# Two more tables looked up by one-hot for the second half of the batch, with double-buffered h1 and a reordered step schedule

A Trainium2 kernel in raw Bass, reviewed for correctness before it was run.

## The reference

~~~python
import numpy as np
import jax
import jax.numpy as jnp
def _softmax(x, axis=-1):
    return jax.nn.softmax(x, axis=axis)
def _gelu(x):
    return jax.nn.gelu(x, approximate=True)
def _silu(x):
    return jax.nn.silu(x)
def _sigmoid(x):
    return jax.nn.sigmoid(x)
def _layernorm(x, axis=-1, eps=1e-05):
    m = jnp.mean(x, axis=axis, keepdims=True)
    v = jnp.var(x, axis=axis, keepdims=True)
    return (x - m) / jnp.sqrt(v + eps)
def _scatter_add(tgt, idx, src, axis=0):
    return tgt.at[idx].add(src)
def _segment_sum(src, seg, n):
    return jax.ops.segment_sum(src, seg, n)
kernel_name = 'mk_dlrm_tower_d1_rec_r8_40f16d'
def setup_inputs(seed: int=0):
    np.random.seed(seed)
    _w = jnp.asarray
    def _rec_inputs():
        import jax
        import jax.numpy as jnp
        _tk = jax.random.key(seed)
        ids = jnp.stack([jax.random.randint(jax.random.fold_in(_tk, 200 + f), (512,), 0, v, jnp.int32) for f, v in enumerate([1000, 12500, 1250, 1000, 125000, 1250, 12500, 1000, 1000, 1250, 1250, 12500, 1250, 1000, 12500, 1250, 1250, 1000, 12500, 1000, 1250, 1250, 12500, 1250, 12500, 12500])], axis=1)
        tbl_0 = 0.05 * jax.random.normal(jax.random.fold_in(_tk, 500 + 0), (1000, 128), jnp.float32)
        tbl_1 = 0.05 * jax.random.normal(jax.random.fold_in(_tk, 500 + 1), (12500, 128), jnp.float32)
        tbl_2 = 0.05 * jax.random.normal(jax.random.fold_in(_tk, 500 + 2), (1250, 128), jnp.float32)
        tbl_3 = 0.05 * jax.random.normal(jax.random.fold_in(_tk, 500 + 3), (1000, 128), jnp.float32)
        tbl_4 = 0.05 * jax.random.normal(jax.random.fold_in(_tk, 500 + 4), (125000, 128), jnp.float32)
        tbl_5 = 0.05 * jax.random.normal(jax.random.fold_in(_tk, 500 + 5), (1250, 128), jnp.float32)
        tbl_6 = 0.05 * jax.random.normal(jax.random.fold_in(_tk, 500 + 6), (12500, 128), jnp.float32)
        tbl_7 = 0.05 * jax.random.normal(jax.random.fold_in(_tk, 500 + 7), (1000, 128), jnp.float32)
        tbl_8 = 0.05 * jax.random.normal(jax.random.fold_in(_tk, 500 + 8), (1000, 128), jnp.float32)
        tbl_9 = 0.05 * jax.random.normal(jax.random.fold_in(_tk, 500 + 9), (1250, 128), jnp.float32)
        tbl_10 = 0.05 * jax.random.normal(jax.random.fold_in(_tk, 500 + 10), (1250, 128), jnp.float32)
        tbl_11 = 0.05 * jax.random.normal(jax.random.fold_in(_tk, 500 + 11), (12500, 128), jnp.float32)
        tbl_12 = 0.05 * jax.random.normal(jax.random.fold_in(_tk, 500 + 12), (1250, 128), jnp.float32)
        tbl_13 = 0.05 * jax.random.normal(jax.random.fold_in(_tk, 500 + 13), (1000, 128), jnp.float32)
        tbl_14 = 0.05 * jax.random.normal(jax.random.fold_in(_tk, 500 + 14), (12500, 128), jnp.float32)
        tbl_15 = 0.05 * jax.random.normal(jax.random.fold_in(_tk, 500 + 15), (1250, 128), jnp.float32)
        tbl_16 = 0.05 * jax.random.normal(jax.random.fold_in(_tk, 500 + 16), (1250, 128), jnp.float32)
        tbl_17 = 0.05 * jax.random.normal(jax.random.fold_in(_tk, 500 + 17), (1000, 128), jnp.float32)
        tbl_18 = 0.05 * jax.random.normal(jax.random.fold_in(_tk, 500 + 18), (12500, 128), jnp.float32)
        tbl_19 = 0.05 * jax.random.normal(jax.random.fold_in(_tk, 500 + 19), (1000, 128), jnp.float32)
        tbl_20 = 0.05 * jax.random.normal(jax.random.fold_in(_tk, 500 + 20), (1250, 128), jnp.float32)
        tbl_21 = 0.05 * jax.random.normal(jax.random.fold_in(_tk, 500 + 21), (1250, 128), jnp.float32)
        tbl_22 = 0.05 * jax.random.normal(jax.random.fold_in(_tk, 500 + 22), (12500, 128), jnp.float32)
        tbl_23 = 0.05 * jax.random.normal(jax.random.fold_in(_tk, 500 + 23), (1250, 128), jnp.float32)
        tbl_24 = 0.05 * jax.random.normal(jax.random.fold_in(_tk, 500 + 24), (12500, 128), jnp.float32)
        tbl_25 = 0.05 * jax.random.normal(jax.random.fold_in(_tk, 500 + 25), (12500, 128), jnp.float32)
        _rk = jax.random.fold_in(_tk, 7)
        r_dense_output = -0.000520686 + 1.00062 * jax.random.normal(jax.random.fold_in(_rk, 101), (512, 128), jnp.float32)
        W_top1 = 0.0405887 * jax.random.normal(jax.random.fold_in(_tk, 801), (607, 512), jnp.float32)
        W_top2 = 0.0441942 * jax.random.normal(jax.random.fold_in(_tk, 802), (512, 256), jnp.float32)
        W_top3 = 0.0625 * jax.random.normal(jax.random.fold_in(_tk, 803), (256, 1), jnp.float32)
        b_top1 = jnp.zeros((512,), jnp.float32)
        b_top2 = jnp.zeros((256,), jnp.float32)
        return (r_dense_output, ids, tbl_0, tbl_1, tbl_2, tbl_3, tbl_4, tbl_5, tbl_6, tbl_7, tbl_8, tbl_9, tbl_10, tbl_11, tbl_12, tbl_13, tbl_14, tbl_15, tbl_16, tbl_17, tbl_18, tbl_19, tbl_20, tbl_21, tbl_22, tbl_23, tbl_24, tbl_25, W_top1, b_top1, W_top2, b_top2, W_top3)
    r_dense_output, ids, tbl_0, tbl_1, tbl_2, tbl_3, tbl_4, tbl_5, tbl_6, tbl_7, tbl_8, tbl_9, tbl_10, tbl_11, tbl_12, tbl_13, tbl_14, tbl_15, tbl_16, tbl_17, tbl_18, tbl_19, tbl_20, tbl_21, tbl_22, tbl_23, tbl_24, tbl_25, W_top1, b_top1, W_top2, b_top2, W_top3 = _rec_inputs()
    def _L0_rec_setup():
        import jax, jax.numpy as jnp
        import numpy as np
        B, NUM_SPARSE, D = (2048, 26, 128)
        key = jax.random.key(seed)
        k1, k2 = jax.random.split(key)
        dense_output = jax.random.normal(k1, (B, D), dtype=jnp.float32)
        embeddings = jax.random.normal(k2, (B, NUM_SPARSE, D), dtype=jnp.float32)
        return {'dense_output': dense_output, 'embeddings': embeddings}
    _L0_rec_all = _L0_rec_setup()
    _L0_rec_in = {k: v for k, v in _L0_rec_all.items() if k in ()}
    del _L0_rec_all
    return {'r_dense_output': r_dense_output, 'ids': ids, 'tbl_0': tbl_0, 'tbl_1': tbl_1, 'tbl_2': tbl_2, 'tbl_3': tbl_3, 'tbl_4': tbl_4, 'tbl_5': tbl_5, 'tbl_6': tbl_6, 'tbl_7': tbl_7, 'tbl_8': tbl_8, 'tbl_9': tbl_9, 'tbl_10': tbl_10, 'tbl_11': tbl_11, 'tbl_12': tbl_12, 'tbl_13': tbl_13, 'tbl_14': tbl_14, 'tbl_15': tbl_15, 'tbl_16': tbl_16, 'tbl_17': tbl_17, 'tbl_18': tbl_18, 'tbl_19': tbl_19, 'tbl_20': tbl_20, 'tbl_21': tbl_21, 'tbl_22': tbl_22, 'tbl_23': tbl_23, 'tbl_24': tbl_24, 'tbl_25': tbl_25, 'W_top1': W_top1, 'b_top1': b_top1, 'W_top2': W_top2, 'b_top2': b_top2, 'W_top3': W_top3}
def reference(r_dense_output, ids, tbl_0, tbl_1, tbl_2, tbl_3, tbl_4, tbl_5, tbl_6, tbl_7, tbl_8, tbl_9, tbl_10, tbl_11, tbl_12, tbl_13, tbl_14, tbl_15, tbl_16, tbl_17, tbl_18, tbl_19, tbl_20, tbl_21, tbl_22, tbl_23, tbl_24, tbl_25, W_top1, b_top1, W_top2, b_top2, W_top3):
    import jax
    import jax.numpy as jnp
    def _L0_rec_ref(dense_output, embeddings):
        import jax, jax.numpy as jnp
        import numpy as np
        B, NUM_SPARSE, D = (2048, 26, 128)
        combined = jnp.concatenate([dense_output[:, None, :], embeddings], axis=1)
        interactions = jnp.einsum('bfd,bgd->bfg', combined, combined)
        F = combined.shape[1]
        iu, ju = jnp.triu_indices(F, k=1)
        interactions_flat = interactions[:, iu, ju]
        return jnp.concatenate([dense_output, interactions_flat], axis=1)
    e = jnp.stack([tbl_0[ids[:, 0]], tbl_1[ids[:, 1]], tbl_2[ids[:, 2]], tbl_3[ids[:, 3]], tbl_4[ids[:, 4]], tbl_5[ids[:, 5]], tbl_6[ids[:, 6]], tbl_7[ids[:, 7]], tbl_8[ids[:, 8]], tbl_9[ids[:, 9]], tbl_10[ids[:, 10]], tbl_11[ids[:, 11]], tbl_12[ids[:, 12]], tbl_13[ids[:, 13]], tbl_14[ids[:, 14]], tbl_15[ids[:, 15]], tbl_16[ids[:, 16]], tbl_17[ids[:, 17]], tbl_18[ids[:, 18]], tbl_19[ids[:, 19]], tbl_20[ids[:, 20]], tbl_21[ids[:, 21]], tbl_22[ids[:, 22]], tbl_23[ids[:, 23]], tbl_24[ids[:, 24]], tbl_25[ids[:, 25]]], axis=1)
    z = _L0_rec_ref(r_dense_output, e)
    z = z.reshape(z.shape[0], -1)
    h = jnp.concatenate([z, r_dense_output], axis=1)
    h = jnp.maximum(h @ W_top1 + b_top1, 0.0)
    h = jnp.maximum(h @ W_top2 + b_top2, 0.0)
    y = h @ W_top3
    return y
_drawn_inputs = setup_inputs
def setup_inputs(seed=0):
    import zlib
    import numpy as np
    out = dict(_drawn_inputs(seed))
    spreads = {'b_top1': (0.0, 0.1), 'b_top2': (0.0, 0.1)}
    factors = {}
    for name, (base, spread) in spreads.items():
        noise = np.random.default_rng([zlib.crc32(name.encode()), seed]).standard_normal(out[name].shape)
        drawn = base * np.exp(spread * noise) if base else spread * noise
        out[name] = jnp.asarray(drawn.astype(out[name].dtype))
    for name, factor in factors.items():
        out[name] = (out[name] * factor).astype(out[name].dtype)
    return out
~~~

## The kernel before

This version passed the check below.

~~~python
from contextlib import ExitStack
import concourse.bass as bass
from concourse import mybir
F32 = mybir.dt.float32
F32R = mybir.dt.float32r
BF16 = mybir.dt.bfloat16
I32 = mybir.dt.int32
ALU = mybir.AluOpType
ACT = mybir.ActivationFunctionType
P = 128
D = 128
BATCH = 512
TILES = BATCH // P
ROWS = [1000, 12500, 1250, 1000, 125000, 1250, 12500, 1000, 1000, 1250, 1250, 12500, 1250, 1000, 12500, 1250, 1250,
        1000, 12500, 1000, 1250, 1250, 12500, 1250, 12500, 12500]
TABLES = len(ROWS)
SLOTS = 32
USED = TABLES + 1
H1, H2 = 512, 256
ONEHOT = [0, 3, 7, 8, 13, 17, 19, 2]
GATHERED = [f for f in range(TABLES) if f not in ONEHOT]
NHOT = len(ONEHOT)
TP = 125
DEPTH = [ROWS[f] // TP for f in ONEHOT]
DEPTHS = (8, 10)
MAXDEPTH = max(DEPTHS)
BY_SCALAR = 1
HOT_BEFORE = [sum(d - BY_SCALAR for d in DEPTH[:j]) for j in range(NHOT + 1)]
SLOT_FEATURE = [0] + [1 + f for f in ONEHOT] + [1 + f for f in GATHERED]
QUAD = 4
ROW_UNITS = [range(q, min(q + QUAD, len(GATHERED))) for q in range(0, len(GATHERED), QUAD)]
NU = len(ROW_UNITS)
GROUPS = P // QUAD
CHUNK = 8
CHUNKS = GROUPS // CHUNK
PITCH = 128
GCOLS = USED - 1
PAIRS = USED * (USED - 1) // 2
KT = 3
KP = PAIRS // KT
WARM_UP = 16
RAW_RING, SPLIT_RING, IDS_RING, HOT_RING, X_RING = 3, 2, 3, 6, 4
def packed_blocks():
    half, b = 14, 7
    blocks = [((g0, 1, ng), (f0, 0, nf)) for g0, ng, f0, nf in
              [(half, USED - half, 0, half), (b, b, 0, b), (3 * b, USED - 3 * b, half, b)]]
    for r in range(1, b):
        m = sum(1 for i in range(4) if i * b + r < USED)
        blocks.append(((r, b, m), (0, b, r)))
    return blocks
def packed_pairs():
    return [(g0 + i * gs, f0 + i * fs + j)
            for (g0, gs, ng), (f0, fs, nf) in packed_blocks() for i in range(ng) for j in range(nf)]
def schedule():
    rows = [[("rows", t, u) for u in range(NU)] for t in range(TILES)]
    early = rows[0] + rows[1][:NHOT - 1 - NU]
    steps = [("hot", 0, 0)]
    for j in range(1, NHOT):
        steps += [("hot", j, 0), early[j - 1]]
    steps += rows[1][NHOT - 1 - NU:]
    for step in ("gram 0", "gram 1", "pairs 0", "l1 0", "pairs 1", "l2 0", "rows 2", "l1 1", "l3 0", "gram 2",
                 "l2 1", "pairs 2", "l3 1", "l1 2", "rows 3", "gram 3", "l2 2", "l3 2", "pairs 3", "l1 3", "l2 3",
                 "l3 3"):
        kind, t = step.split()
        steps += rows[int(t)] if kind == "rows" else [(kind, int(t), 0)]
    return steps
STEPS = schedule()
X_UNITS = [s for s in STEPS if s[0] in ("hot", "rows")]
X_INDEX = {s: n for n, s in enumerate(X_UNITS)}
BY_VECTOR = [n >= 2 * NHOT - 1 and n % 2 == 1 for n in range(len(X_UNITS))]
def copies(n, by_vector):
    return BY_VECTOR[:n].count(by_vector)
def units_before(step):
    before = STEPS[:STEPS.index(step)]
    return len([s for s in before if s in X_INDEX]), len([s for s in before if s[0] == "gram"])
def build(nc, gather_ids, hot_ids, consts, tables, dense_t, w_dense, w_dense2, w_pairs, b1, w2, b2, w3, out):
    with ExitStack() as ctx:
        def sb(name, shape, dt=F32):
            return ctx.enter_context(nc.sbuf_tensor(name, shape, dt))
        def psum(name, shape, dt=F32):
            return ctx.enter_context(nc.psum_tensor(name, shape, dt))
        def sem(name):
            return ctx.enter_context(nc.semaphore(name))
        idx = sb("idx", [P, TILES, len(GATHERED)], I32)
        ident_s = sb("ident", [P, P])
        ident = ident_s[:]
        numbers = sb("numbers", [TP, 4 * MAXDEPTH])
        row_number, minus_row_number = [
            {d: numbers[:, (i + s) * MAXDEPTH:(i + s + 1) * MAXDEPTH] for i, d in enumerate(DEPTHS)} for s in (0, 2)]
        rows = sb("rows", [P, TILES, len(GATHERED), D])
        raw = sb("raw", [TP, RAW_RING, MAXDEPTH, D])
        hi = sb("hi", [TP, SPLIT_RING, MAXDEPTH, D], F32R)
        lo = sb("lo", [TP, SPLIT_RING, MAXDEPTH, D], F32R)
        ids_b = sb("ids_b", [TP, IDS_RING, BATCH], I32)
        hot = sb("hot", [TP, HOT_RING, BATCH], F32R)
        hot_s = sb("hot_s", [TP, 2, BY_SCALAR, BATCH], F32R)
        distance = sb("distance", [TP, BATCH])
        zeros = sb("zeros", [P, BATCH // 2])
        dense = sb("dense", [P, BATCH])
        x_t = sb("x_t", [P, BATCH, SLOTS])
        prod = sb("prod", [P, 2, GCOLS, GROUPS])
        PW = 4 * 7 * (SLOTS + 1)
        prod_b = sb("prod_b", [P, PW])
        packed = sb("packed", [P, 2, PAIRS])
        z_t = sb("z_t", [P, KT, P])
        wd = sb("wd", [P, H1])
        wd2 = sb("wd2", [P, H1])
        wds = sb("wds", [P, H1])
        wp = sb("wp", [P, KT, H1])
        w2s = sb("w2s", [P, H1 // P, H2])
        w3s = sb("w3s", [P, H2 // P])
        b2s = sb("b2s", [P, H2 // P])
        h1 = sb("h1", [P, H1])
        h2 = sb("h2", [P, H2])
        y = sb("y", [1, BATCH])
        ps_g = [psum(f"ps_g{i}", [P, CHUNK, PITCH]) for i in range(2)]
        ps_x = [psum(f"ps_x{i}", [P, BATCH])[:] for i in range(2)]
        ps_x += [ps_g[0][:, i * (CHUNK // 2):(i + 1) * (CHUNK // 2), :].rearrange("p c n -> p (c n)") for i in range(2)]
        ps_l23 = psum("ps_l23", [P, 512])
        ps_l1 = psum("ps_l1", [P, H1])
        idx_in = sem("idx_in")
        numbers_in = sem("numbers_in")
        ident_in = sem("ident_in")
        raw_in = [sem(f"raw_in{i}") for i in range(RAW_RING)]
        ids_in = [sem(f"ids_in{i}") for i in range(IDS_RING)]
        dense_in = sem("dense_in")
        wd_in = sem("wd_in")
        wp_in = sem("wp_in")
        w2_in = sem("w2_in")
        rows_in = [[sem(f"rows_in{t}_{u}") for u in range(NU)] for t in range(TILES)]
        pad_set = sem("pad_set")
        dense_set = sem("dense_set")
        ones_set = sem("ones_set")
        wd_summed = sem("wd_summed")
        hi_ready = sem("hi_ready")
        lo_ready = sem("lo_ready")
        hot_ready = sem("hot_ready")
        hot_used = sem("hot_used")
        hot_s_ready = sem("hot_s_ready")
        distance_ready = sem("distance_ready")
        zeros_set = sem("zeros_set")
        x_ready = sem("x_ready")
        x_copied = {False: sem("x_copied_by_scalar"), True: sem("x_copied_by_vector")}
        gram_ready = sem("gram_ready")
        gram_copied = sem("gram_copied")
        turned = sem("turned")
        pairs_packed = sem("pairs_packed")
        pairs_turned = sem("pairs_turned")
        z_ready = sem("z_ready")
        l1_ready = sem("l1_ready")
        h1_ready = sem("h1_ready")
        l2_ready = sem("l2_ready")
        h2_ready = sem("h2_ready")
        l3_ready = sem("l3_ready")
        y_ready = sem("y_ready")
        out_done = sem("out_done")
        def x_places(unit):
            kind, a, u = unit
            bank = ps_x[X_INDEX[unit] % X_RING]
            if kind == "hot":
                return x_t[:, :, 1 + a], bank
            g = ROW_UNITS[u]
            return (x_t[:, a * P:(a + 1) * P, 1 + NHOT + g[0]:1 + NHOT + g[-1] + 1],
                    bank[:, 0:len(g) * P].rearrange("d (s b) -> d b s", b=P))
        NBLOCKS = len(packed_blocks())
        block = ctx.enter_context(nc.Block())
        @block.sync
        def _(sp):
            sp.dma_start(idx[:], gather_ids).then_inc(idx_in, 16)
            for j in range(NHOT):
                if j >= RAW_RING:
                    sp.wait_ge(lo_ready, j - RAW_RING + 1)
                sp.dma_start(raw[:, j % RAW_RING, 0:DEPTH[j], :],
                             tables[ONEHOT[j]].rearrange("(p k) d -> p k d", p=TP)).then_inc(raw_in[j % RAW_RING], 16)
                if j >= IDS_RING:
                    sp.wait_ge(hot_ready, HOT_BEFORE[j - IDS_RING + 1])
                    sp.wait_ge(hot_s_ready, BY_SCALAR * (j - IDS_RING + 1))
                sp.dma_start(ids_b[:, j % IDS_RING, :],
                             hot_ids[j:j + 1, :].to_broadcast([TP, BATCH])).then_inc(ids_in[j % IDS_RING], 16)
                if j == 0:
                    sp.dma_start(numbers[:], consts[0:TP, P:]).then_inc(numbers_in, 16)
                if j == 1:
                    sp.dma_start(ident_s[:], consts[:, 0:P]).then_inc(ident_in, 16)
                    sp.dma_start(dense[:], dense_t).then_inc(dense_in, 16)
                if j == NHOT - 1:
                    sp.dma_start(wd[:], w_dense).then_inc(wd_in, 16)
                    sp.dma_start(wd2[:], w_dense2).then_inc(wd_in, 16)
                    sp.dma_start(wp[0:KP, :, :], w_pairs.rearrange("(k p) n -> p k n", p=KP)).then_inc(wp_in, 16)
                    sp.dma_start(wp[KP:KP + 1, KT - 1, :], b1).then_inc(wp_in, 16)
                    sp.dma_start(w2s[:], w2.rearrange("(k p) n -> p k n", p=P)).then_inc(w2_in, 16)
                    sp.dma_start(w3s[:], w3).then_inc(w2_in, 16)
                    sp.dma_start(b2s[:], b2).then_inc(w2_in, 16)
            sp.wait_ge(y_ready, TILES)
            sp.dma_start(out, y[:]).then_inc(out_done, 16)
            sp.wait_ge(out_done, 16)
        @block.gpsimd
        def _(pool):
            pool.wait_ge(idx_in, 16)
            for t in range(TILES):
                for u in range(NU):
                    for g in ROW_UNITS[u]:
                        pool.indirect_dma_start(rows[:, t, g, :], None, tables[GATHERED[g]],
                                                bass.IndirectOffsetOnAxis(idx[:, t, g:g + 1], 0)
                                                ).then_inc(rows_in[t][u], 16)
        @block.tensor
        def _(pe):
            def x_bank(unit):
                n = X_INDEX[unit]
                grams = units_before(unit)[1]
                if n % X_RING >= 2 and grams:
                    pe.wait_ge(gram_copied, QUAD * CHUNKS * grams)
                if n >= X_RING:
                    m = n - X_RING
                    pe.wait_ge(x_copied[BY_VECTOR[m]], copies(m + 1, BY_VECTOR[m]))
                return ps_x[n % X_RING]
            def hot_rows(j):
                bank = x_bank(("hot", j, 0))
                pe.wait_ge(hi_ready, j + 1)
                pe.wait_ge(lo_ready, j + 1)
                for k in range(DEPTH[j]):
                    n, ks = HOT_BEFORE[j] + k, k - (DEPTH[j] - BY_SCALAR)
                    if ks < 0:
                        pe.wait_ge(hot_ready, n + 1)
                        one_hot = hot[:, n % HOT_RING, :]
                    else:
                        pe.wait_ge(hot_s_ready, BY_SCALAR * j + ks + 1)
                        one_hot = hot_s[:, j % 2, ks, :]
                    pe.matmul(bank, hi[:, j % SPLIT_RING, k, :], one_hot, start=(k == 0), stop=False)
                    last = pe.matmul(bank, lo[:, j % SPLIT_RING, k, :], one_hot,
                                     start=False, stop=(k == DEPTH[j] - 1))
                    if ks < 0:
                        last.then_inc(hot_used, 1)
                last.then_inc(x_ready, 1)
            def gathered_rows(t, u):
                bank = x_bank(("rows", t, u))
                pe.wait_ge(ident_in, 16)
                pe.wait_ge(rows_in[t][u], 16 * len(ROW_UNITS[u]))
                for i, g in enumerate(ROW_UNITS[u]):
                    last = pe.transpose(bank[:, i * P:(i + 1) * P], rows[:, t, g, :], ident)
                last.then_inc(x_ready, 1)
            def gram(t):
                units = units_before(("gram", t, 0))[0]
                for by_vector in (False, True):
                    if copies(units, by_vector):
                        pe.wait_ge(x_copied[by_vector], copies(units, by_vector))
                if t == 0:
                    pe.wait_ge(pad_set, 1)
                    pe.wait_ge(dense_set, 1)
                x = x_t[:, t * P:(t + 1) * P, :].rearrange("d (i q) s -> d i q s", q=QUAD)
                pairs_before = len([s for s in STEPS[:STEPS.index(("gram", t, 0))] if s[0] == "pairs"])
                for c in range(CHUNKS):
                    n = t * CHUNKS + c
                    if c == 1 and pairs_before:
                        pe.wait_ge(z_ready, pairs_before)
                    if n >= 2:
                        pe.wait_ge(gram_copied, QUAD * (n - 1))
                    for i in range(CHUNK):
                        last = pe.matmul(ps_g[n % 2][:, i, 0:QUAD * GCOLS],
                                         x[:, c * CHUNK + i, :, :].rearrange("d q s -> d (q s)"),
                                         x[:, c * CHUNK + i, :, 1:USED], start=True, stop=True)
                    last.then_inc(gram_ready, 1)
            def turn_pairs(t):
                pe.wait_ge(pairs_packed, NBLOCKS * (t + 1))
                done = units_before(("pairs", t, 0))[1]
                if done > t + 1:
                    pe.wait_ge(gram_copied, QUAD * CHUNKS * done)
                if t >= 1:
                    pe.wait_ge(z_ready, t)
                for k in range(KT):
                    last = pe.transpose(ps_g[1][0:KP, k, :], packed[:, t % 2, k * KP:(k + 1) * KP], ident)
                last.then_inc(pairs_turned, 1)
            def layer1(t):
                if t == 0:
                    pe.wait_ge(wd_summed, 1)
                    pe.wait_ge(wp_in, 32)
                    pe.wait_ge(ones_set, 1)
                if t >= 1:
                    pe.wait_ge(h1_ready, t)
                for k in range(-1, KT):
                    if k == 0:
                        pe.wait_ge(z_ready, t + 1)
                    for n in range(H1 // P):
                        o, cols = ps_l1[:, n * P:(n + 1) * P], slice(n * P, (n + 1) * P)
                        if k < 0:
                            pe.matmul(o, wds[:, cols], dense[:, t * P:(t + 1) * P], start=(n == 0), stop=False,
                                      skip_group_check=True)
                        else:
                            kp = KP + (k == KT - 1)
                            last = pe.matmul(o, wp[0:kp, k, cols], z_t[0:kp, k, :], start=False,
                                             stop=(k == KT - 1), skip_group_check=True)
                last.then_inc(l1_ready, 1)
            def layer2(t):
                if t == 0:
                    pe.wait_ge(w2_in, 48)
                else:
                    pe.wait_ge(y_ready, t)
                pe.wait_ge(h1_ready, t + 1)
                for n in range(H2 // P):
                    for k in range(H1 // P):
                        last = pe.matmul(ps_l23[:, n * P:(n + 1) * P], w2s[:, k, n * P:(n + 1) * P],
                                         h1[:, k * P:(k + 1) * P], start=(k == 0), stop=(k == H1 // P - 1))
                last.then_inc(l2_ready, 1)
            def layer3(t):
                pe.wait_ge(h2_ready, (H2 // P) * (t + 1))
                for k in range(H2 // P):
                    last = pe.matmul(ps_l23[0:1, 384:384 + P], w3s[:, k:k + 1], h2[:, k * P:(k + 1) * P],
                                     start=(k == 0), stop=(k == H2 // P - 1))
                last.then_inc(l3_ready, 1)
            pe.wait_ge(zeros_set, 1)
            for _ in range(WARM_UP):
                pe.matmul(ps_l1[:], zeros[:].bitcast(BF16)[:, 0:P], zeros[:].bitcast(BF16), start=True, stop=True)
            for kind, a, u in STEPS:
                if kind == "hot":
                    hot_rows(a)
                elif kind == "rows":
                    gathered_rows(a, u)
                else:
                    {"gram": gram, "pairs": turn_pairs, "l1": layer1, "l2": layer2, "l3": layer3}[kind](a)
        @block.scalar
        def _(act):
            def high_part(j):
                act.wait_ge(raw_in[j % RAW_RING], 16 * (j // RAW_RING + 1))
                if j >= SPLIT_RING:
                    act.wait_ge(x_ready, X_INDEX[("hot", j - SPLIT_RING, 0)] + 1)
                act.activation(hi[:, j % SPLIT_RING, 0:DEPTH[j], :], raw[:, j % RAW_RING, 0:DEPTH[j], :],
                               ACT.Copy).then_inc(hi_ready, 1)
            def one_hot(j):
                act.wait_ge(ids_in[j % IDS_RING], 16 * (j // IDS_RING + 1))
                if j == 0:
                    act.wait_ge(numbers_in, 16)
                for ks in range(BY_SCALAR):
                    k = DEPTH[j] - BY_SCALAR + ks
                    n = BY_SCALAR * j + ks
                    if n >= 1:
                        act.wait_ge(hot_s_ready, n)
                    act.activation(distance[:], ids_b[:, j % IDS_RING, :], ACT.Abs,
                                   bias=minus_row_number[DEPTH[j]][:, k:k + 1]).then_inc(distance_ready, 1)
                    act.wait_ge(distance_ready, n + 1)
                    act.activation(hot_s[:, j % 2, ks, :], distance[:], ACT.Relu, bias=1.0,
                                   scale=-2.0).then_inc(hot_s_ready, 1)
            def copy_x(unit):
                n = X_INDEX[unit]
                if BY_VECTOR[n]:
                    return
                act.wait_ge(x_ready, n + 1)
                to, bank = x_places(unit)
                act.activation(to, bank, ACT.Copy).then_inc(x_copied[False], 1)
            def copy_gram(t):
                if t >= 2:
                    act.wait_ge(turned, t - 1)
                for c in range(CHUNKS):
                    n = t * CHUNKS + c
                    act.wait_ge(gram_ready, n + 1)
                    for q in range(QUAD):
                        p = slice(q * SLOTS, (q + 1) * SLOTS)
                        act.activation(prod[p, t % 2, :, c * CHUNK:(c + 1) * CHUNK].rearrange("p g i -> p i g"),
                                       ps_g[n % 2][p, :, q * GCOLS:(q + 1) * GCOLS], ACT.Copy
                                       ).then_inc(gram_copied, 1)
            def relu1(t):
                act.wait_ge(l1_ready, t + 1)
                if t >= 1:
                    act.wait_ge(l2_ready, t)
                act.activation(h1[:], ps_l1[:], ACT.Relu).then_inc(h1_ready, 1)
            def relu2(t):
                act.wait_ge(l2_ready, t + 1)
                if t == 0:
                    act.wait_ge(w2_in, 48)
                if t >= 1:
                    act.wait_ge(l3_ready, t)
                for n in range(H2 // P):
                    act.activation(h2[:, n * P:(n + 1) * P], ps_l23[:, n * P:(n + 1) * P], ACT.Relu,
                                   bias=b2s[:, n:n + 1]).then_inc(h2_ready, 1)
            high_part(0)
            one_hot(0)
            high_part(1)
            one_hot(1)
            for step in STEPS:
                kind, a, u = step
                if kind in ("hot", "rows"):
                    copy_x(step)
                    if kind == "hot" and a + 2 < NHOT:
                        high_part(a + 2)
                        one_hot(a + 2)
                elif kind == "gram":
                    copy_gram(a)
                elif kind == "l1":
                    relu1(a)
                elif kind == "l2":
                    relu2(a)
        @block.vector
        def _(dve):
            def low_part(j):
                dve.wait_ge(hi_ready, j + 1)
                dve.tensor_tensor(lo[:, j % SPLIT_RING, 0:DEPTH[j], :], raw[:, j % RAW_RING, 0:DEPTH[j], :],
                                  hi[:, j % SPLIT_RING, 0:DEPTH[j], :].bitcast(F32),
                                  ALU.subtract).then_inc(lo_ready, 1)
            def one_hot(j):
                dve.wait_ge(ids_in[j % IDS_RING], 16 * (j // IDS_RING + 1))
                for k in range(DEPTH[j] - BY_SCALAR):
                    n = HOT_BEFORE[j] + k
                    if n >= HOT_RING:
                        dve.wait_ge(hot_used, n - HOT_RING + 1)
                    dve.tensor_scalar(hot[:, n % HOT_RING, :], ids_b[:, j % IDS_RING, :],
                                      row_number[DEPTH[j]][:, k:k + 1], None,
                                      ALU.is_equal).then_inc(hot_ready, 1)
            def turn_gram(t):
                dve.wait_ge(gram_copied, QUAD * CHUNKS * (t + 1))
                if t >= 1:
                    dve.wait_ge(pairs_packed, NBLOCKS * t)
                dve.transpose(prod_b[:, 0:GCOLS * SLOTS], prod[:, t % 2, :, :].rearrange("p g i -> p (g i)")
                              ).then_inc(turned, 1)
                dve.wait_ge(turned, t + 1)
                if t >= 2:
                    dve.wait_ge(pairs_turned, t - 1)
                at = 0
                for (g0, gs, ng), (f0, fs, nf) in packed_blocks():
                    step = gs * SLOTS + fs
                    first = (g0 - 1) * SLOTS + f0
                    base = first // step * step if step > SLOTS else first - first % SLOTS
                    v = prod_b[:, base:base + ng * step].rearrange("p (m s) -> p m s", s=step)
                    o = packed[:, t % 2, at:at + ng * nf].rearrange("p (m s) -> p m s", s=nf)
                    dve.tensor_copy(o, v[:, :, first - base:first - base + nf]).then_inc(pairs_packed, 1)
                    at += ng * nf
            def copy_z(t):
                dve.wait_ge(pairs_turned, t + 1)
                if t >= 1:
                    dve.wait_ge(l1_ready, t)
                dve.tensor_copy(z_t[0:KP, :, :], ps_g[1][0:KP, 0:KT, :]
                                ).then_inc(z_ready, 1)
            def copy_y(t):
                dve.wait_ge(l3_ready, t + 1)
                dve.tensor_copy(y[:, t * P:(t + 1) * P], ps_l23[0:1, 384:384 + P]).then_inc(y_ready, 1)
            def copy_x(unit):
                n = X_INDEX[unit]
                if not BY_VECTOR[n]:
                    return
                dve.wait_ge(x_ready, n + 1)
                to, bank = x_places(unit)
                dve.tensor_copy(to, bank).then_inc(x_copied[True], 1)
            dve.memset(zeros[:], 0.0).then_inc(zeros_set, 1)
            dve.memset(z_t[96:P, KT - 1, :], 1.0).then_inc(ones_set, 1)
            dve.memset(x_t[:, :, USED:SLOTS], 0.0).then_inc(pad_set, 1)
            dve.wait_ge(numbers_in, 16)
            dve.wait_ge(ones_set, 1)
            for j in range(NHOT):
                low_part(j)
                one_hot(j)
                if j == 0:
                    dve.wait_ge(dense_in, 16)
                    dve.tensor_copy(x_t[:, :, 0].rearrange("d (t i q) -> d t i q", t=TILES, q=QUAD),
                                    dense[:].rearrange("d (t q i) -> d t i q", t=TILES, q=QUAD)
                                    ).then_inc(dense_set, 1)
            dve.wait_ge(wd_in, 32)
            dve.tensor_tensor(wds[:], wd[:], wd2[:], ALU.add).then_inc(wd_summed, 1)
            for step in STEPS:
                kind, a, _ = step
                if kind in ("hot", "rows"):
                    copy_x(step)
                elif kind == "gram":
                    turn_gram(a)
                elif kind == "pairs":
                    copy_z(a)
                elif kind == "l3":
                    copy_y(a)
def kernel(**inputs):
    import numpy as np
    import concourse.bacc as bacc
    from concourse import mybir as mb
    from concourse.bass_utils import run_bass_kernel_spmd as run
    nc = bacc.Bacc("TRN2", target_bir_lowering=False, num_devices=1)
    ids = np.ascontiguousarray(inputs["ids"])
    w1 = np.ascontiguousarray(inputs["W_top1"])
    number = {}
    for f in range(USED):
        for g in range(f + 1, USED):
            number[f, g] = D + len(number)
    order = [number[tuple(sorted((SLOT_FEATURE[g], SLOT_FEATURE[f])))] for g, f in packed_pairs()]
    consts = np.zeros((P, P + 4 * MAXDEPTH), np.float32)
    consts[:, 0:P] = np.eye(P, dtype=np.float32)
    for i, depth in enumerate(DEPTHS):
        for p in range(TP):
            for k in range(depth):
                consts[p, P + i * MAXDEPTH + k] = p * depth + k
                consts[p, P + (i + 2) * MAXDEPTH + k] = -(p * depth + k)
    placed = ids.reshape(TILES, QUAD, GROUPS, TABLES).transpose(0, 2, 1, 3).reshape(BATCH, TABLES)
    data = {
        "gather_ids": placed[:, GATHERED].reshape(TILES, P, len(GATHERED)).transpose(1, 0, 2),
        "hot_ids": placed[:, ONEHOT].T,
        "consts": consts,
        "dense_t": np.asarray(inputs["r_dense_output"]).T,
        "w_dense": w1[0:D],
        "w_dense2": w1[D + PAIRS:],
        "w_pairs": w1[order],
        "b1": np.asarray(inputs["b_top1"]).reshape(1, H1),
        "w2": inputs["W_top2"],
        "b2": np.asarray(inputs["b_top2"]).reshape(H2 // P, P).T,
        "w3": np.asarray(inputs["W_top3"]).reshape(H2 // P, P).T,
    }
    for f in range(TABLES):
        data[f"tbl_{f}"] = inputs[f"tbl_{f}"]
    arrays, ap = {}, {}
    for name, a in data.items():
        a = np.ascontiguousarray(a)
        arrays[f"in_{name}"] = a
        ap[name] = nc.dram_tensor(f"in_{name}", a.shape, mb.dt.from_np(a.dtype), kind="ExternalInput").ap()
    o = nc.dram_tensor("out_0", (1, BATCH), mb.dt.float32, kind="ExternalOutput").ap()
    build(nc, ap["gather_ids"], ap["hot_ids"], ap["consts"], [ap[f"tbl_{f}"] for f in range(TABLES)], ap["dense_t"],
          ap["w_dense"], ap["w_dense2"], ap["w_pairs"], ap["b1"], ap["w2"], ap["b2"], ap["w3"], o)
    r = run(nc, [arrays], core_ids=[0])
    return r.results[0]["out_0"].reshape(BATCH, 1)
~~~

## The change

Tables 5 and 9 move from indirect gathers to one-hot matmuls for batch tiles 2 and 3 only, which takes four gathers off the GpSimd queue. Feature slots now follow one common `ORDER`, and the row units are listed per tile because the gathered range starts at 8 or at 10. `h1` gets two buffers so that layer 1 of one tile no longer waits for layer 2 of the tile before it. The step list is reordered so that the tail keeps TensorE busy between dependent layers.

~~~diff
--- before.py
+++ after.py
@@ -16,21 +16,23 @@
 TABLES = len(ROWS)
 SLOTS = 32
 USED = TABLES + 1
 H1, H2 = 512, 256
-ONEHOT = [0, 3, 7, 8, 13, 17, 19, 2]
-GATHERED = [f for f in range(TABLES) if f not in ONEHOT]
+HOT_FROM = [(0, 0), (3, 0), (7, 0), (8, 0), (13, 0), (17, 0), (19, 0), (2, 0), (5, 2), (9, 2)]
+ONEHOT = [f for f, _ in HOT_FROM]
+FROM = [t * P for _, t in HOT_FROM]
 NHOT = len(ONEHOT)
+ORDER = ONEHOT + [f for f in range(TABLES) if f not in ONEHOT]
+HOT_IN = [sum(first <= t for _, first in HOT_FROM) for t in range(TILES)]
 TP = 125
 DEPTH = [ROWS[f] // TP for f in ONEHOT]
 DEPTHS = (8, 10)
 MAXDEPTH = max(DEPTHS)
 BY_SCALAR = 1
 HOT_BEFORE = [sum(d - BY_SCALAR for d in DEPTH[:j]) for j in range(NHOT + 1)]
-SLOT_FEATURE = [0] + [1 + f for f in ONEHOT] + [1 + f for f in GATHERED]
+SLOT_FEATURE = [0] + [1 + f for f in ORDER]
 QUAD = 4
-ROW_UNITS = [range(q, min(q + QUAD, len(GATHERED))) for q in range(0, len(GATHERED), QUAD)]
-NU = len(ROW_UNITS)
+ROW_UNITS = [[range(q, min(q + QUAD, TABLES)) for q in range(HOT_IN[t], TABLES, QUAD)] for t in range(TILES)]
 GROUPS = P // QUAD
 CHUNK = 8
 CHUNKS = GROUPS // CHUNK
 PITCH = 128
@@ -51,17 +53,17 @@
 def packed_pairs():
     return [(g0 + i * gs, f0 + i * fs + j)
             for (g0, gs, ng), (f0, fs, nf) in packed_blocks() for i in range(ng) for j in range(nf)]
 def schedule():
-    rows = [[("rows", t, u) for u in range(NU)] for t in range(TILES)]
-    early = rows[0] + rows[1][:NHOT - 1 - NU]
+    rows = [[("rows", t, u) for u in range(len(ROW_UNITS[t]))] for t in range(TILES)]
+    early = rows[0] + rows[1]
     steps = [("hot", 0, 0)]
     for j in range(1, NHOT):
         steps += [("hot", j, 0), early[j - 1]]
-    steps += rows[1][NHOT - 1 - NU:]
-    for step in ("gram 0", "gram 1", "pairs 0", "l1 0", "pairs 1", "l2 0", "rows 2", "l1 1", "l3 0", "gram 2",
-                 "l2 1", "pairs 2", "l3 1", "l1 2", "rows 3", "gram 3", "l2 2", "l3 2", "pairs 3", "l1 3", "l2 3",
-                 "l3 3"):
+    steps += early[NHOT - 1:]
+    for step in ("gram 0", "gram 1", "pairs 0", "l1 0", "pairs 1", "l2 0", "rows 2", "l3 0", "gram 2", "l1 1",
+                 "pairs 2", "l2 1", "l3 1", "rows 3", "gram 3", "l1 2", "pairs 3", "l1 3", "l2 2", "l2 3",
+                 "l3 2", "l3 3"):
         kind, t = step.split()
         steps += rows[int(t)] if kind == "rows" else [(kind, int(t), 0)]
     return steps
 STEPS = schedule()
@@ -80,15 +82,15 @@
         def psum(name, shape, dt=F32):
             return ctx.enter_context(nc.psum_tensor(name, shape, dt))
         def sem(name):
             return ctx.enter_context(nc.semaphore(name))
-        idx = sb("idx", [P, TILES, len(GATHERED)], I32)
+        idx = sb("idx", [P, TILES, TABLES], I32)
         ident_s = sb("ident", [P, P])
         ident = ident_s[:]
         numbers = sb("numbers", [TP, 4 * MAXDEPTH])
         row_number, minus_row_number = [
             {d: numbers[:, (i + s) * MAXDEPTH:(i + s + 1) * MAXDEPTH] for i, d in enumerate(DEPTHS)} for s in (0, 2)]
-        rows = sb("rows", [P, TILES, len(GATHERED), D])
+        rows = sb("rows", [P, TILES, TABLES - HOT_IN[0], D])
         raw = sb("raw", [TP, RAW_RING, MAXDEPTH, D])
         hi = sb("hi", [TP, SPLIT_RING, MAXDEPTH, D], F32R)
         lo = sb("lo", [TP, SPLIT_RING, MAXDEPTH, D], F32R)
         ids_b = sb("ids_b", [TP, IDS_RING, BATCH], I32)
@@ -109,9 +111,9 @@
         wp = sb("wp", [P, KT, H1])
         w2s = sb("w2s", [P, H1 // P, H2])
         w3s = sb("w3s", [P, H2 // P])
         b2s = sb("b2s", [P, H2 // P])
-        h1 = sb("h1", [P, H1])
+        h1 = sb("h1", [P, 2, H1])
         h2 = sb("h2", [P, H2])
         y = sb("y", [1, BATCH])
         ps_g = [psum(f"ps_g{i}", [P, CHUNK, PITCH]) for i in range(2)]
         ps_x = [psum(f"ps_x{i}", [P, BATCH])[:] for i in range(2)]
@@ -126,9 +128,9 @@
         dense_in = sem("dense_in")
         wd_in = sem("wd_in")
         wp_in = sem("wp_in")
         w2_in = sem("w2_in")
-        rows_in = [[sem(f"rows_in{t}_{u}") for u in range(NU)] for t in range(TILES)]
+        rows_in = [[sem(f"rows_in{t}_{u}") for u in range(len(ROW_UNITS[t]))] for t in range(TILES)]
         pad_set = sem("pad_set")
         dense_set = sem("dense_set")
         ones_set = sem("ones_set")
         wd_summed = sem("wd_summed")
@@ -157,11 +159,11 @@
         def x_places(unit):
             kind, a, u = unit
             bank = ps_x[X_INDEX[unit] % X_RING]
             if kind == "hot":
-                return x_t[:, :, 1 + a], bank
-            g = ROW_UNITS[u]
-            return (x_t[:, a * P:(a + 1) * P, 1 + NHOT + g[0]:1 + NHOT + g[-1] + 1],
+                return x_t[:, FROM[a]:, 1 + a], bank[:, FROM[a]:]
+            g = ROW_UNITS[a][u]
+            return (x_t[:, a * P:(a + 1) * P, 1 + g[0]:1 + g[-1] + 1],
                     bank[:, 0:len(g) * P].rearrange("d (s b) -> d b s", b=P))
         NBLOCKS = len(packed_blocks())
         block = ctx.enter_context(nc.Block())
         @block.sync
@@ -196,11 +198,11 @@
         @block.gpsimd
         def _(pool):
             pool.wait_ge(idx_in, 16)
             for t in range(TILES):
-                for u in range(NU):
-                    for g in ROW_UNITS[u]:
-                        pool.indirect_dma_start(rows[:, t, g, :], None, tables[GATHERED[g]],
+                for u, unit in enumerate(ROW_UNITS[t]):
+                    for g in unit:
+                        pool.indirect_dma_start(rows[:, t, g - HOT_IN[0], :], None, tables[ORDER[g]],
                                                 bass.IndirectOffsetOnAxis(idx[:, t, g:g + 1], 0)
                                                 ).then_inc(rows_in[t][u], 16)
         @block.tensor
         def _(pe):
@@ -224,20 +226,21 @@
                         one_hot = hot[:, n % HOT_RING, :]
                     else:
                         pe.wait_ge(hot_s_ready, BY_SCALAR * j + ks + 1)
                         one_hot = hot_s[:, j % 2, ks, :]
-                    pe.matmul(bank, hi[:, j % SPLIT_RING, k, :], one_hot, start=(k == 0), stop=False)
-                    last = pe.matmul(bank, lo[:, j % SPLIT_RING, k, :], one_hot,
+                    pe.matmul(bank[:, FROM[j]:], hi[:, j % SPLIT_RING, k, :], one_hot[:, FROM[j]:],
+                              start=(k == 0), stop=False)
+                    last = pe.matmul(bank[:, FROM[j]:], lo[:, j % SPLIT_RING, k, :], one_hot[:, FROM[j]:],
                                      start=False, stop=(k == DEPTH[j] - 1))
                     if ks < 0:
                         last.then_inc(hot_used, 1)
                 last.then_inc(x_ready, 1)
             def gathered_rows(t, u):
                 bank = x_bank(("rows", t, u))
                 pe.wait_ge(ident_in, 16)
-                pe.wait_ge(rows_in[t][u], 16 * len(ROW_UNITS[u]))
-                for i, g in enumerate(ROW_UNITS[u]):
-                    last = pe.transpose(bank[:, i * P:(i + 1) * P], rows[:, t, g, :], ident)
+                pe.wait_ge(rows_in[t][u], 16 * len(ROW_UNITS[t][u]))
+                for i, g in enumerate(ROW_UNITS[t][u]):
+                    last = pe.transpose(bank[:, i * P:(i + 1) * P], rows[:, t, g - HOT_IN[0], :], ident)
                 last.then_inc(x_ready, 1)
             def gram(t):
                 units = units_before(("gram", t, 0))[0]
                 for by_vector in (False, True):
@@ -297,9 +300,9 @@
                 pe.wait_ge(h1_ready, t + 1)
                 for n in range(H2 // P):
                     for k in range(H1 // P):
                         last = pe.matmul(ps_l23[:, n * P:(n + 1) * P], w2s[:, k, n * P:(n + 1) * P],
-                                         h1[:, k * P:(k + 1) * P], start=(k == 0), stop=(k == H1 // P - 1))
+                                         h1[:, t % 2, k * P:(k + 1) * P], start=(k == 0), stop=(k == H1 // P - 1))
                 last.then_inc(l2_ready, 1)
             def layer3(t):
                 pe.wait_ge(h2_ready, (H2 // P) * (t + 1))
                 for k in range(H2 // P):
@@ -332,12 +335,12 @@
                     k = DEPTH[j] - BY_SCALAR + ks
                     n = BY_SCALAR * j + ks
                     if n >= 1:
                         act.wait_ge(hot_s_ready, n)
-                    act.activation(distance[:], ids_b[:, j % IDS_RING, :], ACT.Abs,
+                    act.activation(distance[:, FROM[j]:], ids_b[:, j % IDS_RING, FROM[j]:], ACT.Abs,
                                    bias=minus_row_number[DEPTH[j]][:, k:k + 1]).then_inc(distance_ready, 1)
                     act.wait_ge(distance_ready, n + 1)
-                    act.activation(hot_s[:, j % 2, ks, :], distance[:], ACT.Relu, bias=1.0,
+                    act.activation(hot_s[:, j % 2, ks, FROM[j]:], distance[:, FROM[j]:], ACT.Relu, bias=1.0,
                                    scale=-2.0).then_inc(hot_s_ready, 1)
             def copy_x(unit):
                 n = X_INDEX[unit]
                 if BY_VECTOR[n]:
@@ -357,11 +360,11 @@
                                        ps_g[n % 2][p, :, q * GCOLS:(q + 1) * GCOLS], ACT.Copy
                                        ).then_inc(gram_copied, 1)
             def relu1(t):
                 act.wait_ge(l1_ready, t + 1)
-                if t >= 1:
-                    act.wait_ge(l2_ready, t)
-                act.activation(h1[:], ps_l1[:], ACT.Relu).then_inc(h1_ready, 1)
+                if t >= 2:
+                    act.wait_ge(l2_ready, t - 1)
+                act.activation(h1[:, t % 2, :], ps_l1[:], ACT.Relu).then_inc(h1_ready, 1)
             def relu2(t):
                 act.wait_ge(l2_ready, t + 1)
                 if t == 0:
                     act.wait_ge(w2_in, 48)
@@ -399,9 +402,9 @@
                 for k in range(DEPTH[j] - BY_SCALAR):
                     n = HOT_BEFORE[j] + k
                     if n >= HOT_RING:
                         dve.wait_ge(hot_used, n - HOT_RING + 1)
-                    dve.tensor_scalar(hot[:, n % HOT_RING, :], ids_b[:, j % IDS_RING, :],
+                    dve.tensor_scalar(hot[:, n % HOT_RING, FROM[j]:], ids_b[:, j % IDS_RING, FROM[j]:],
                                       row_number[DEPTH[j]][:, k:k + 1], None,
                                       ALU.is_equal).then_inc(hot_ready, 1)
             def turn_gram(t):
                 dve.wait_ge(gram_copied, QUAD * CHUNKS * (t + 1))
@@ -483,9 +486,9 @@
                 consts[p, P + i * MAXDEPTH + k] = p * depth + k
                 consts[p, P + (i + 2) * MAXDEPTH + k] = -(p * depth + k)
     placed = ids.reshape(TILES, QUAD, GROUPS, TABLES).transpose(0, 2, 1, 3).reshape(BATCH, TABLES)
     data = {
-        "gather_ids": placed[:, GATHERED].reshape(TILES, P, len(GATHERED)).transpose(1, 0, 2),
+        "gather_ids": placed[:, ORDER].reshape(TILES, P, TABLES).transpose(1, 0, 2),
         "hot_ids": placed[:, ONEHOT].T,
         "consts": consts,
         "dense_t": np.asarray(inputs["r_dense_output"]).T,
         "w_dense": w1[0:D],
~~~

## The check

The check is the build for the chip, then a run in the instruction-level simulator with its race detector on. The run must end, and the outputs must be finite and agree with the reference within bounds. The ways it can end:

A. it passes
B. a data race: two accesses to the same memory (SBUF, PSUM or DRAM) that nothing orders, a PSUM bank conflict among them
C. a semaphore race: a wait that different increments can meet, or an increment or clear that is not ordered with a wait and can change what the wait sees
D. deadlock or hang: instructions wait on each other for ever, whether the build finds the cycle, the simulator stops, or the run times out
E. NaN or inf turns up in an output or on the way
F. wrong values: finite, but they differ from the reference by more than the check allows
G. a read of memory that was never written or still holds another tile's data, or an access out of bounds
H. the build refuses the kernel: no space, an operand or instruction that the hardware rules do not allow, or a check of the builder such as low-precision accumulation
I. the chip stops the program with an error

## The review, before the run

**Slots and layouts.** `HOT_IN` is [8, 8, 10, 10], so `ROW_UNITS` has 5, 5, 4 and 4 units. Tiles 0 and 1 gather g = 8..25 into slots 9..26. Tiles 2 and 3 gather g = 10..25 into slots 11..26. Hot units 8 and 9 fill slots 9 and 10 from column 256 on, through `x_t[:, FROM[a]:, 1 + a]`. Every slot is written exactly once per tile. `rows[:, t, g - HOT_IN[0], :]` spans 0..17 of 18. `idx`, `placed[:, ORDER]`, `tables[ORDER[g]]` and `SLOT_FEATURE` agree. Safe.

**Partial one-hots.** The writers of `hot`, `hot_s` and `distance`, the matmul operand and the PSUM output all start at `FROM[j]`. Nothing unwritten is read, and the first matmul has `start=(k == 0)` on the same columns. Safe.

**Space.** SBUF comes to about 205,240 bytes per partition against roughly 208 KiB usable (212,992). PSUM is still eight banks. Row semaphores drop from 20 to 18. Safe.

**X ring.** There are 28 units, and hot j sits at index 2j-1. `BY_VECTOR` starts at n = 19, after all hot work, so VectorE is never asked for a copy while it still owes one-hots. `x_bank` waits for unit n-4 on the right counter. Units 22, 23, 26 and 27 use `ps_g[0]` and also wait for 32 or 48 `gram_copied`. Safe.

**raw, hi, lo and ids rings.** With ten hot units the counts extend unchanged. The `raw_in` target reaches 64 for j = 9, and `hot_s[:, j % 2]` is still guarded by `x_ready` of hot j-2 in `high_part`. Safe.

**h1.** `relu1(t)` writes `h1[:, t % 2, :]` after `l2_ready >= t - 1`, so layer 2 of t-2 has finished. `layer1(t)` waits `h1_ready >= t` before it reuses `ps_l1`. Safe.

**ps_g[1] and z_t in the new order.**
- `copy_z(2)` needs `l1_ready` 2, and l1 1 precedes pairs 2.
- `copy_z(3)` needs `l1_ready` 3, and l1 2 precedes pairs 3.
- Gram 3 waits for `z_ready` 3, which pairs 2 supplies.

Safe.

**ps_l23 and the tail order: least trust.** `layer2` and `layer3` share this bank. Reuse is guarded in `layer2` by `pe.wait_ge(y_ready, t)` for t >= 1, and the diff leaves that line alone.

The old tail ran "l2 2", "l3 2", ..., "l2 3", "l3 3". The new tail is `"l1 3", "l2 2", "l2 3", "l3 2", "l3 3"`. TensorE executes STEPS in order:

1. l2 2 waits for `y_ready >= 2`. Both l3 0 and l3 1 are earlier, so it runs.
2. l2 3 waits for `y_ready >= 3`.
3. The only increment of `y_ready` is in `copy_y`. The third one is `copy_y(2)`, which first does `dve.wait_ge(l3_ready, 3)`.
4. The third `l3_ready` increment comes from `layer3(2)`. That is step "l3 2", which stands behind l2 3 in TensorE's own stream.

So TensorE waits for VectorE, and VectorE waits for a TensorE instruction queued behind that wait. `y_ready` stays at 2. ScalarE finishes `relu2(2)`, then sits in `relu2(3)` on `l2_ready >= 4`. SyncE waits for `y_ready >= TILES`, which is 4, so the output DMA is never issued. Nothing in the cycle depends on timing.

The doubled `h1` lifts one constraint on running l2 2 and l2 3 back to back. The single `ps_l23` with its `y_ready` guard still forbids it.

**Anything earlier?** Up to l2 2, every wait in the new order has its increment in an earlier step of each engine's stream. The bank and buffer guards above are intact, so no race should be reported before the stall.

Chances: A 1%, B 2%, C 1%, D 93%, E 0.5%, F 0.5%, G 0.5%, H 1%, I 0.5%.

Forecast: D

## The result

The version deadlocked.

~~~text
DeadlockException: Deadlock detected!
simulate(): machine quiescent with 7 timeline(s) still parked — deadlock:
  core 0 I-1028: parked on SemWait { wait: SyncWait { sync_type: semaphore, id: 156, ant_name: Some("y_ready"), wait_mode: sem_ge_imm, wait_value: Some(3), wait_reg: None }, receive_overhead_ns: 12 }
  core 0 I-105: parked on SemWait { wait: SyncWait { sync_type: semaphore, id: 156, ant_name: Some("y_ready"), wait_mode: sem_ge_imm, wait_value: Some(4), wait_reg: None }, receive_overhead_ns: 0 }
  core 0 I-1274: parked on SemWait { wait: SyncWait { sync_type: semaphore, id: 153, ant_name: Some("l2_ready"), wait_mode: sem_ge_imm, wait_value: Some(4), wait_reg: None }, receive_overhead_ns: 4 }
  core 0 I-1543: parked on SemWait { wait: SyncWait { sync_type: semaphore, id: 155, ant_name: Some("l3_ready"), wait_mode: sem_ge_imm, wait_value: Some(3), wait_reg: None }, receive_overhead_ns: 7 }
  core 0 I-1545: parked on DeviceAcquire { device: Engine { engine: DVE, component: WAIT_STAGE }, role: OTHER, parts: DeviceParts { mask: 65535, mode: 0 } }
  core 0 I-1550: parked on DeviceAcquire { device: Engine { engine: DVE, component: WAIT_STAGE }, role: OTHER, parts: DeviceParts { mask: 65535, mode: 0 } }
  core 0 I-1560: parked on SemWait { wait: SyncWait { sync_type: semaphore, id: 96, ant_name: Some("barrier_Pool_Activation_PE_DVE_SP_gather"), wait_mode: sem_ge_imm, wait_value: Some(4), wait_reg: None }, receive_overhead_ns: 8 }
  Core 0: PE waits for DVE, DVE waits for PE.
  Core 0: PE is stuck at I-1028 (EventSemaphore, just before kernel.py:303): y_ready (Sem156) is 2 and must be >= 3. DVE I-1543 (TensorCopy, kernel.py:435) would add 1, but DVE is stuck at it; 1 more instruction would add to it.
  Core 0: DVE is stuck at I-1543 (TensorCopy, kernel.py:435): l3_ready (Sem155) is 2 and must be >= 3. PE I-1039 (Matmult, kernel.py:309) would add 1, but comes 10 instructions after I-1028, where PE is stuck; 1 more instruction would add to it.
  Core 0: ACT is stuck at I-1274 (EventSemaphore, just before kernel.py:374): l2_ready (Sem153) is 3 and must be >= 4. PE I-1036 (Matmult, kernel.py:303) would add 1, but comes 8 instructions after I-1028, where PE is stuck.
  Core 0: PL is stuck at I-1560 (EventSemaphore, just after kernel.py:204): barrier_Pool_Activation_PE_DVE_SP_gather (Sem96) is 0 and must be >= 4. ACT I-1551 (Drain, just after kernel.py:374) would add 1, but comes 4 instructions after I-1274, where ACT is stuck; 3 more instructions would add to it.
[cut]
~~~

## The repair

A later version passed the same check. Against the failing version:

~~~diff
--- before.py
+++ after.py
@@ -113,13 +113,14 @@
         w3s = sb("w3s", [P, H2 // P])
         b2s = sb("b2s", [P, H2 // P])
         h1 = sb("h1", [P, 2, H1])
-        h2 = sb("h2", [P, H2])
+        h2 = sb("h2", [P, 2, H2])
         y = sb("y", [1, BATCH])
         ps_g = [psum(f"ps_g{i}", [P, CHUNK, PITCH]) for i in range(2)]
         ps_x = [psum(f"ps_x{i}", [P, BATCH])[:] for i in range(2)]
         ps_x += [ps_g[0][:, i * (CHUNK // 2):(i + 1) * (CHUNK // 2), :].rearrange("p c n -> p (c n)") for i in range(2)]
         ps_l23 = psum("ps_l23", [P, 512])
         ps_l1 = psum("ps_l1", [P, H1])
+        ps_l23 = [ps_l23[:]] * (TILES - 1) + [ps_x[2]]
         idx_in = sem("idx_in")
         numbers_in = sem("numbers_in")
         ident_in = sem("ident_in")
@@ -295,18 +296,20 @@
             def layer2(t):
                 if t == 0:
                     pe.wait_ge(w2_in, 48)
+                elif t < TILES - 1:
+                    pe.wait_ge(y_ready, t)
                 else:
-                    pe.wait_ge(y_ready, t)
+                    pe.wait_ge(gram_copied, QUAD * CHUNKS * TILES)
                 pe.wait_ge(h1_ready, t + 1)
                 for n in range(H2 // P):
                     for k in range(H1 // P):
-                        last = pe.matmul(ps_l23[:, n * P:(n + 1) * P], w2s[:, k, n * P:(n + 1) * P],
+                        last = pe.matmul(ps_l23[t][:, n * P:(n + 1) * P], w2s[:, k, n * P:(n + 1) * P],
                                          h1[:, t % 2, k * P:(k + 1) * P], start=(k == 0), stop=(k == H1 // P - 1))
                 last.then_inc(l2_ready, 1)
             def layer3(t):
                 pe.wait_ge(h2_ready, (H2 // P) * (t + 1))
                 for k in range(H2 // P):
-                    last = pe.matmul(ps_l23[0:1, 384:384 + P], w3s[:, k:k + 1], h2[:, k * P:(k + 1) * P],
+                    last = pe.matmul(ps_l23[t][0:1, 384:384 + P], w3s[:, k:k + 1], h2[:, t % 2, k * P:(k + 1) * P],
                                      start=(k == 0), stop=(k == H2 // P - 1))
                 last.then_inc(l3_ready, 1)
             pe.wait_ge(zeros_set, 1)
@@ -368,10 +371,10 @@
                 act.wait_ge(l2_ready, t + 1)
                 if t == 0:
                     act.wait_ge(w2_in, 48)
-                if t >= 1:
-                    act.wait_ge(l3_ready, t)
+                if t >= 2:
+                    act.wait_ge(l3_ready, t - 1)
                 for n in range(H2 // P):
-                    act.activation(h2[:, n * P:(n + 1) * P], ps_l23[:, n * P:(n + 1) * P], ACT.Relu,
+                    act.activation(h2[:, t % 2, n * P:(n + 1) * P], ps_l23[t][:, n * P:(n + 1) * P], ACT.Relu,
                                    bias=b2s[:, n:n + 1]).then_inc(h2_ready, 1)
             high_part(0)
             one_hot(0)
@@ -432,7 +435,7 @@
                                 ).then_inc(z_ready, 1)
             def copy_y(t):
                 dve.wait_ge(l3_ready, t + 1)
-                dve.tensor_copy(y[:, t * P:(t + 1) * P], ps_l23[0:1, 384:384 + P]).then_inc(y_ready, 1)
+                dve.tensor_copy(y[:, t * P:(t + 1) * P], ps_l23[t][0:1, 384:384 + P]).then_inc(y_ready, 1)
             def copy_x(unit):
                 n = X_INDEX[unit]
                 if not BY_VECTOR[n]:
~~~

## Which parts matter

Each of these was run through the same check:

- only the part of the repair at lines 116 to 116 (from `h2 = sb("h2", [P, H2])`) of the failing version: was refused by the build ("IndexError: slice (Some(0), Some(128), None) for dimension 1 is out of range [0, 2] for [128, 2, 256] /   line 510, in kernel: build(nc, ap["gather_ids"], ap["hot_ids"], ap["consts"], [ap[f"tbl_{f}"] for f in range(TABLES)], ap["dense_t"], /   line 207, in build: @block.tensor")
- only the part of the repair at lines 298 to 299 (from `else:`) of the failing version: failed with a data race ("PsumBankConflict: PSUM bank conflict (core 0): Activation READ(ps_l23) and the earlier PE WRITE(ps_l23) both use PSUM bank 6, partitions 0-31, and nothing orders them: the earlier instruction is PE instruction #490 and engine Activation is only synchronized with PE instructions through #488. Two engines may not access one 2048-byte PSUM bank within the same 32-partition quadrant at the same time, reads included and whether or not their bytes overlap (here partitions 0-127 on PE and 0-127 on Activation): the bank is one single-ported RAM per partition and")
- only the part of the repair at lines 303 to 303 (from `last = pe.matmul(ps_l23[:, n * P:(n + 1) * P], w2s[:, k, n * P:(n + 1)`) of the failing version: was refused by the build ("IndexError: too many indices for AP: access pattern is 1-dimensional, but 2 were indexed /   line 510, in kernel: build(nc, ap["gather_ids"], ap["hot_ids"], ap["consts"], [ap[f"tbl_{f}"] for f in range(TABLES)], ap["dense_t"], /   line 207, in build: @block.tensor")
- only the part of the repair at lines 309 to 309 (from `last = pe.matmul(ps_l23[0:1, 384:384 + P], w3s[:, k:k + 1], h2[:, k * `) of the failing version: was refused by the build ("IndexError: too many indices for AP: access pattern is 1-dimensional, but 2 were indexed /   line 510, in kernel: build(nc, ap["gather_ids"], ap["hot_ids"], ap["consts"], [ap[f"tbl_{f}"] for f in range(TABLES)], ap["dense_t"], /   line 207, in build: @block.tensor")
- only the part of the repair at lines 371 to 435 (from `if t >= 1:`) of the failing version: was refused by the build ("IndexError: too many indices for AP: access pattern is 2-dimensional, but 3 were indexed /   line 510, in kernel: build(nc, ap["gather_ids"], ap["hot_ids"], ap["consts"], [ap[f"tbl_{f}"] for f in range(TABLES)], ap["dense_t"], /   line 322, in build: @block.scalar")
- the repair without its part at lines 116 to 116 (from `h2 = sb("h2", [P, H2])`) of the failing version: was refused by the build ("IndexError: too many indices for AP: access pattern is 2-dimensional, but 3 were indexed /   line 513, in kernel: build(nc, ap["gather_ids"], ap["hot_ids"], ap["consts"], [ap[f"tbl_{f}"] for f in range(TABLES)], ap["dense_t"], /   line 208, in build: @block.tensor")

## Why

The fault is the new tail of the step list, `"l1 3", "l2 2", "l2 3"` followed by `"l3 2", "l3 3"`, set against a wait that was left as it was. `layer2` guards the reuse of `ps_l23` with `pe.wait_ge(y_ready, t)` for every t >= 1. That guard is only good if l3 of tile t-1 stands before l2 of tile t in TensorE's stream. The old list kept that order ("l2 2", "l3 2", ..., "l2 3"). The new one does not.

In code order on TensorE, l2 3 comes first and l3 2 comes after it. On VectorE, `copy_y(2)` comes before `copy_y(3)`. So:

- TensorE stops in l2 3 at `y_ready` >= 3. The wait value is t, so this is t = 3. The message shows I-1028 with `y_ready` at 2.
- The third `y_ready` increment is on `copy_y(2)`, which waits for `l3_ready` >= t + 1 = 3. That is I-1543, and `l3_ready` is 2.
- The third `l3_ready` increment is on the last matmul of l3 2, I-1039, 10 instructions after I-1028. Layer 2 has 2 x 4 = 8 matmuls and layer 3 has 2, which gives the 8 and the 10 in the message.

TensorE waits for VectorE, and VectorE waits for an instruction queued behind TensorE's own wait. The other stalls follow from this. ScalarE waits for `l2_ready` >= 4 in `relu2(3)`. I-105 waits for `y_ready` >= 4, which is SyncE's `sp.wait_ge(y_ready, TILES)`. GpSimd waits at the closing barrier.

The repair breaks the cycle in `layer2`. For t = 3 the `y_ready` wait becomes `pe.wait_ge(gram_copied, QUAD * CHUNKS * TILES)`, which is 4 x 4 x 4 = 64, and its increments need neither l3 2 nor l2 3.

That wait alone is not enough. Run by itself it ended in a PSUM bank conflict: an Activation read of `ps_l23` against an earlier, unordered PE write in bank 6. By code order this fits `relu2(2)` still reading while l2 3 writes. The message does not name the trips.

The second half of the cure is therefore the separate bank, `ps_l23 = [ps_l23[:]] * (TILES - 1) + [ps_x[2]]`, with `ps_l23[t]` at each use. `ps_x[2]` is half of `ps_g[0]`. Gram 3 is its last writer and `copy_gram(3)` its last reader, and 64 `gram_copied` covers that reader. The old guard protected a real reuse, and for the last tile the repair replaces both the guard and the reuse, so this is a cure.

By the code, the second `h2` buffer and the relaxed `act.wait_ge(l3_ready, t - 1)` are not needed to cure the deadlock. With one `h2`, `relu2(3)` would wait for l3 2, which TensorE reaches after l2 3 without needing `relu2(3)`. They let `relu2(3)` run beside l3 2. No run separates them. Apart from the run of the wait change, the attempts to apply single parts, or to leave out the `h2` line, were refused by the build over mismatched indices, so they say nothing about the stall.

A smaller repair would put "l3 2" back before "l2 3" in the list and keep one bank (not run). The one-hot tables, the row units and the doubled `h1` do not enter the cycle.

## On a chip

Yes, it would hang on a chip. The cycle is made of semaphore waits in in-order engine streams and does not depend on timing. The Trainium skill's page "Debugging Trainium Hangs" lists an unsatisfiable set of semaphore waits as a cause of kernel-level hangs.

## The review in hindsight

The review was right in both letter and cause. The deciding step was to read `pe.wait_ge(y_ready, t)` against the new order: "That is step "l3 2", which stands behind l2 3 in TensorE's own stream". It followed the third `y_ready` increment back through `copy_y(2)` to `l3_ready` 3, and the tool reports that cycle, with `y_ready` left at 2. Its account of ScalarE stuck in `relu2(3)` and SyncE stuck at 4 also matches the parked list.

It named the single `ps_l23` behind the doubled `h1` as the remaining constraint, and the repair gives the last tile another bank. One small slip did not matter: "hot j sits at index 2j-1" does not hold for hot 0, which sits at 0.

## What to carry to other kernels

When steps of an in-order engine are reordered, list each wait in the moved steps and in the steps they moved past, and find the step that makes its last needed increment. If the chain of increments leads back to a step later in the same stream, the kernel deadlocks whatever the timing. Doubling one buffer does not free the order while the next buffer in the chain is single and its guard unchanged. Here, replacing the guard without giving the data its own bank turned the deadlock into a PSUM bank conflict, as the run of the wait change alone showed.
